# Streaming of the attention weights and late FFN parameters moved from the sync queue to the ScalarE queue, with the FFN load waits regrouped

A Trainium2 kernel in raw Bass, reviewed for correctness before it was run.

## The reference

~~~python
import numpy as np
import jax
import jax.numpy as jnp
def _softmax(x, axis=-1):
    return jax.nn.softmax(x, axis=axis)
def _gelu(x):
    return jax.nn.gelu(x, approximate=True)
def _silu(x):
    return jax.nn.silu(x)
def _sigmoid(x):
    return jax.nn.sigmoid(x)
def _layernorm(x, axis=-1, eps=1e-05):
    m = jnp.mean(x, axis=axis, keepdims=True)
    v = jnp.var(x, axis=axis, keepdims=True)
    return (x - m) / jnp.sqrt(v + eps)
def _scatter_add(tgt, idx, src, axis=0):
    return tgt.at[idx].add(src)
def _segment_sum(src, seg, n):
    return jax.ops.segment_sum(src, seg, n)
kernel_name = 'mk_adaln_d1_jaxref_r8_c57417'
def setup_inputs(seed: int=0):
    np.random.seed(seed)
    _w = jnp.asarray
    def _L0_attn_setup():
        import jax, jax.numpy as jnp
        import numpy as np
        BLOCK = 32
        NUM_HEADS = 16
        HEAD_DIM = 128
        FP4_GRID = jnp.array([0.0, 0.5, 1.0, 1.5, 2.0, 3.0, 4.0, 6.0], dtype=jnp.float32)
        def quantize_to_mxfp4(w, block_size=BLOCK):
            D, F = w.shape
            blocks = w.reshape(D // block_size, block_size, F)
            amax = jnp.max(jnp.abs(blocks), axis=1)
            e = jnp.floor(jnp.log2(jnp.maximum(amax, 1e-12) / 6.0))
            scale = jnp.exp2(e)
            v = blocks / scale[:, None, :]
            idx = jnp.argmin(jnp.abs(jnp.abs(v)[..., None] - FP4_GRID), axis=-1)
            codes = jnp.sign(v) * FP4_GRID[idx]
            return (codes.reshape(D, F).astype(jnp.float32), scale.astype(jnp.float32))
        def _mxfp4_matmul(x, codes, scales, block_size=BLOCK):
            w = codes * jnp.repeat(scales, block_size, axis=0)
            return x @ w
        key = jax.random.key(seed)
        ks = jax.random.split(key, 9)
        B, S, D = (2, 256, 256)
        feat = NUM_HEADS * HEAD_DIM
        x = jax.random.normal(ks[0], (B, S, D), dtype=jnp.float32)
        def make_w(k, din, dout):
            w = jax.random.normal(k, (din, dout), dtype=jnp.float32) * (1.0 / np.sqrt(din))
            return quantize_to_mxfp4(w, BLOCK)
        wq_codes, wq_scales = make_w(ks[1], D, feat)
        wk_codes, wk_scales = make_w(ks[2], D, feat)
        wv_codes, wv_scales = make_w(ks[3], D, feat)
        wo_codes, wo_scales = make_w(ks[4], feat, D)
        bq = jnp.zeros((feat,), jnp.float32)
        bk = jnp.zeros((feat,), jnp.float32)
        bv = jnp.zeros((feat,), jnp.float32)
        bo = jnp.zeros((D,), jnp.float32)
        return {'x': x, 'wq_codes': wq_codes, 'wq_scales': wq_scales, 'bq': bq, 'wk_codes': wk_codes, 'wk_scales': wk_scales, 'bk': bk, 'wv_codes': wv_codes, 'wv_scales': wv_scales, 'bv': bv, 'wo_codes': wo_codes, 'wo_scales': wo_scales, 'bo': bo}
    _L0_attn_in = _L0_attn_setup()
    def _L0_ffn_setup():
        import jax, jax.numpy as jnp
        import numpy as np
        B_, S_, H_, O_ = (4, 256, 256, 256)
        E_, R_ = (8, 16)
        LORA_ALPHA = 16.0
        key = jax.random.key(seed)
        ks = jax.random.split(key, 5)
        x = jax.random.normal(ks[0], (B_, S_, H_), dtype=jnp.float32)
        W = jax.random.normal(ks[1], (O_, H_), dtype=jnp.float32) * 0.02
        gate_w = jax.random.normal(ks[2], (E_, H_), dtype=jnp.float32) * 0.02
        A = jax.random.normal(ks[3], (E_, R_, H_), dtype=jnp.float32) * 0.02
        B = jax.random.normal(ks[4], (E_, O_, R_), dtype=jnp.float32) * 0.02
        return {'x': x, 'W': W, 'gate_w': gate_w, 'A': A, 'B': B}
    _L0_ffn_in = _L0_ffn_setup()
    _L0_c = _w((lambda *s: np.random.randn(*s).astype(np.float32) * 0.05)(4, 256))
    _L0_wmod = _w((lambda *s: np.random.randn(*s).astype(np.float32) * 0.05)(256, 6 * 256) * 256 ** (-0.5))
    _d = {'L0_attn_x': _L0_attn_in['x'], 'L0_attn_wq_codes': _L0_attn_in['wq_codes'], 'L0_attn_wq_scales': _L0_attn_in['wq_scales'], 'L0_attn_bq': _L0_attn_in['bq'], 'L0_attn_wk_codes': _L0_attn_in['wk_codes'], 'L0_attn_wk_scales': _L0_attn_in['wk_scales'], 'L0_attn_bk': _L0_attn_in['bk'], 'L0_attn_wv_codes': _L0_attn_in['wv_codes'], 'L0_attn_wv_scales': _L0_attn_in['wv_scales'], 'L0_attn_bv': _L0_attn_in['bv'], 'L0_attn_wo_codes': _L0_attn_in['wo_codes'], 'L0_attn_wo_scales': _L0_attn_in['wo_scales'], 'L0_attn_bo': _L0_attn_in['bo'], 'L0_ffn_W': _L0_ffn_in['W'], 'L0_ffn_gate_w': _L0_ffn_in['gate_w'], 'L0_ffn_A': _L0_ffn_in['A'], 'L0_ffn_B': _L0_ffn_in['B'], 'L0_c': _L0_c, 'L0_wmod': _L0_wmod}
    _x0 = _d['L0_attn_x']
    _d['L0_attn_x'] = jax.random.normal(jax.random.fold_in(jax.random.key(seed), 1), (4, 512, 256), dtype=_x0.dtype)
    del _x0
    return _d
def reference(L0_attn_x, L0_attn_wq_codes, L0_attn_wq_scales, L0_attn_bq, L0_attn_wk_codes, L0_attn_wk_scales, L0_attn_bk, L0_attn_wv_codes, L0_attn_wv_scales, L0_attn_bv, L0_attn_wo_codes, L0_attn_wo_scales, L0_attn_bo, L0_ffn_W, L0_ffn_gate_w, L0_ffn_A, L0_ffn_B, L0_c, L0_wmod):
    def _L0_attn_ref(x, wq_codes, wq_scales, bq, wk_codes, wk_scales, bk, wv_codes, wv_scales, bv, wo_codes, wo_scales, bo):
        import jax, jax.numpy as jnp
        import numpy as np
        BLOCK = 32
        NUM_HEADS = 16
        HEAD_DIM = 128
        FP4_GRID = jnp.array([0.0, 0.5, 1.0, 1.5, 2.0, 3.0, 4.0, 6.0], dtype=jnp.float32)
        def quantize_to_mxfp4(w, block_size=BLOCK):
            D, F = w.shape
            blocks = w.reshape(D // block_size, block_size, F)
            amax = jnp.max(jnp.abs(blocks), axis=1)
            e = jnp.floor(jnp.log2(jnp.maximum(amax, 1e-12) / 6.0))
            scale = jnp.exp2(e)
            v = blocks / scale[:, None, :]
            idx = jnp.argmin(jnp.abs(jnp.abs(v)[..., None] - FP4_GRID), axis=-1)
            codes = jnp.sign(v) * FP4_GRID[idx]
            return (codes.reshape(D, F).astype(jnp.float32), scale.astype(jnp.float32))
        def _mxfp4_matmul(x, codes, scales, block_size=BLOCK):
            w = codes * jnp.repeat(scales, block_size, axis=0)
            return x @ w
        B, S, D = x.shape
        q = _mxfp4_matmul(x, wq_codes, wq_scales) + bq
        k = _mxfp4_matmul(x, wk_codes, wk_scales) + bk
        v = _mxfp4_matmul(x, wv_codes, wv_scales) + bv
        q = q.reshape(B, S, NUM_HEADS, HEAD_DIM)
        k = k.reshape(B, S, NUM_HEADS, HEAD_DIM)
        v = v.reshape(B, S, NUM_HEADS, HEAD_DIM)
        scores = jnp.einsum('bqhd,bkhd->bhqk', q, k) / jnp.sqrt(jnp.float32(HEAD_DIM))
        attn = jax.nn.softmax(scores, axis=-1)
        out = jnp.einsum('bhqk,bkhd->bqhd', attn, v).reshape(B, S, NUM_HEADS * HEAD_DIM)
        return _mxfp4_matmul(out, wo_codes, wo_scales) + bo
    def _L0_ffn_ref(x, W, gate_w, A, B):
        import jax, jax.numpy as jnp
        import numpy as np
        B_, S_, H_, O_ = (4, 256, 256, 256)
        E_, R_ = (8, 16)
        LORA_ALPHA = 16.0
        bsz, seq, hid = x.shape
        E = gate_w.shape[0]
        x_flat = x.reshape(-1, hid)
        out = x_flat @ W.T
        logits = x_flat @ gate_w.T
        probs = jax.nn.softmax(logits, axis=-1)
        topk_w, topk_idx = jax.lax.top_k(probs, 2)
        topk_w = topk_w / jnp.sum(topk_w, axis=-1, keepdims=True)
        onehot = jax.nn.one_hot(topk_idx, E, dtype=x.dtype)
        wmat = jnp.einsum('tk,tke->te', topk_w, onehot) * LORA_ALPHA
        h = jnp.einsum('th,erh->etr', x_flat, A)
        hw = h * wmat.T[:, :, None]
        lora = jnp.einsum('etr,eor->to', hw, B)
        return (out + lora).reshape(bsz, seq, -1)
    x = L0_attn_x
    mod = (_silu(L0_c) @ L0_wmod).reshape(L0_c.shape[0], 6, 1, -1)
    sa, ca, ga, sb, cb, gb = (mod[:, 0], mod[:, 1], mod[:, 2], mod[:, 3], mod[:, 4], mod[:, 5])
    ga = (2 * (ga >= 0) - 1) * jnp.maximum(jnp.abs(ga), 0.25)
    gb = (2 * (gb >= 0) - 1) * jnp.maximum(jnp.abs(gb), 0.25)
    h = _layernorm(x, axis=-1) * (1 + ca) + sa
    x = x + ga * _L0_attn_ref(h, L0_attn_wq_codes, L0_attn_wq_scales, L0_attn_bq, L0_attn_wk_codes, L0_attn_wk_scales, L0_attn_bk, L0_attn_wv_codes, L0_attn_wv_scales, L0_attn_bv, L0_attn_wo_codes, L0_attn_wo_scales, L0_attn_bo)
    h = _layernorm(x, axis=-1) * (1 + cb) + sb
    x = x + gb * _L0_ffn_ref(h, L0_ffn_W, L0_ffn_gate_w, L0_ffn_A, L0_ffn_B)
    return x
_drawn_inputs = setup_inputs
def setup_inputs(seed=0):
    import zlib
    import numpy as np
    out = dict(_drawn_inputs(seed))
    spreads = {'L0_attn_bq': (0.0, 0.8),
     'L0_attn_bk': (0.0, 2.0),
     'L0_attn_bv': (0.0, 1.65),
     'L0_attn_bo': (0.0, 2.0)}
    factors = {'L0_attn_wq_codes': 3.465,
     'L0_attn_wq_scales': 8.0,
     'L0_attn_wk_codes': 3.484,
     'L0_attn_wk_scales': 8.0,
     'L0_attn_wv_codes': 2.944,
     'L0_attn_wv_scales': 8.0,
     'L0_attn_wo_scales': 5.008,
     'L0_ffn_W': 8.0,
     'L0_ffn_gate_w': 8.0,
     'L0_ffn_A': 8.0,
     'L0_ffn_B': 8.0}
    for name, (base, spread) in spreads.items():
        noise = np.random.default_rng([zlib.crc32(name.encode()), seed]).standard_normal(out[name].shape)
        drawn = base * np.exp(spread * noise) if base else spread * noise
        out[name] = jnp.asarray(drawn.astype(out[name].dtype))
    for name, factor in factors.items():
        out[name] = (out[name] * factor).astype(out[name].dtype)
    return out
~~~

## The kernel before

This version passed the check below.

Parts that the change does not touch are left out, as marked.

~~~python
import concourse.bass as bass
from concourse import mybir
from contextlib import ExitStack
def kernel_body(
    nc: bass.Bass,
    x: bass.AP,
    wq_codes: bass.AP,
    wq_scales: bass.AP,
    bq: bass.AP,
    wk_codes: bass.AP,
    wk_scales: bass.AP,
    bk: bass.AP,
    wv_codes: bass.AP,
    wv_scales: bass.AP,
    bv: bass.AP,
    wo_codes: bass.AP,
    wo_scales: bass.AP,
    bo: bass.AP,
    ffn_w: bass.AP,
    gate_w: bass.AP,
    lora_a: bass.AP,
    lora_b: bass.AP,
# ... lines 23 to 25 left out
):
    f32 = mybir.dt.float32
    f32r = mybir.dt.float32r
    ALU = mybir.AluOpType
    ACT = mybir.ActivationFunctionType
    AX = mybir.AxisListType
    B, S, D = x.shape
    FEAT = wq_codes.shape[1]
    HD = 128
    P = 128
    PAIRS = FEAT // (2 * HD)
    PW = 2 * HD
    DC = D // P
    QT = S // P
    BLK = D // wq_scales.shape[0]
    NB = P // BLK
    SPB = 2
    SPP = SPB * B
    EXP, RANK = lora_a.shape[0], lora_a.shape[1]
    ER = EXP * RANK
    O = ffn_w.shape[0]
    LORA_ALPHA = 16.0
    EPS = 1e-5
    MODS = wmod.shape[1] // P
    SA, CA, GA, SB, CB, GB = (DC * i for i in range(6))
    NT = B * QT
    SCORE_SCALE = float(HD) ** -0.5
    assert D == 256 and S == 512 and ER == P and B == 4
    with ExitStack() as ctx:
        def sb(name, shape, dt=f32):
            return ctx.enter_context(nc.sbuf_tensor(name, shape, dt))
        def sem(name):
            return ctx.enter_context(nc.semaphore(name))
# ... lines 59 to 77 left out
        G = P // 32
# ... lines 79 to 84 left out
        NH = FEAT // P
        VECS = 3 * NH + DC
# ... lines 87 to 93 left out
        c_silu = sb("c_silu", [P, B * DC])
        modT = sb("modT", [P, MODS, B])
        ga_bo = sb("ga_bo", [P, DC, B])
        gb_row = sb("gb_row", [P, B, D])
# ... lines 98 to 103 left out
        one = ones[:, 0]
        wmod_2 = stage[:, 0:4].rearrange("p i n -> p (i n)").rearrange("p (c n) -> p c n", c=DC)
        w_raw = stage[:, 4].rearrange("p (c d) -> p c d", c=O // P)
        a_raw = stage[:, 5, 0:D]
        g_raw = stage[0:EXP, 5, D:2 * D]
        b_raw = stage[:, 6, 0:O].rearrange("p (c e r) -> p c e r", c=O // P, e=EXP)
        guard = sb("guard", [P, 2, 2, DC, B])
        lora = pT32[:, 0].rearrange("p a i k q -> p (a i k q)").rearrange("p (t n) -> p t n", n=ER)
# ... lines 112 to 120 left out
        GROUPS = 2
        GT = NT // GROUPS
# ... lines 123 to 130 left out
        def bank(name):
            return ctx.enter_context(nc.psum_tensor(name, [P, S], f32))
# ... lines 133 to 138 left out
        ident_0, ident_ok, iota_ok, half_ok = (sem(n) for n in ("ident_0", "ident_ok", "iota_ok", "half_ok"))
        ld_c, c_tr, ld_vec, vec_tr, vec_ok, ld_wmod, ld_wmod2, ld_ffn = (
            sem(n) for n in ("ld_c", "c_tr", "ld_vec", "vec_tr", "vec_ok", "ld_wmod", "ld_wmod2", "ld_ffn"))
        ld_x_first = sem("ld_x_first")
        ld_x = [sem(f"ld_x{b}") for b in range(B)]
        ld_w = {m: sem(f"ld_w{m}") for m in "qkvo"}
        c_exped, silu_step, mod_mm, mod_ok = (sem(n) for n in ("c_exped", "silu_step", "mod_mm", "mod_ok"))
        mod2_mm, guard_step, guard_ok, gbb_mm, gbb_ok = (
            sem(n) for n in ("mod2_mm", "guard_step", "guard_ok", "gbb_mm", "gbb_ok"))
        silu_ok = sem("silu_ok")
        bias_ok = sem("bias_ok")
        ffn_tr, ffn_ev = sem("ffn_tr"), sem("ffn_ev")
        ln_step, ln_var, ln_rstd, z_ok = (sem(n) for n in ("ln_step", "ln_var", "ln_rstd", "z_ok"))
        h_tr, h_ev, h_hi, h_lo = (sem(n) for n in ("h_tr", "h_ev", "h_hi", "h_lo"))
        w_prod = {m: sem(f"w{m}_prod") for m in "qkvo"}
        wq_scaled = sem("wq_scaled")
        w_hi_ok = {m: sem(f"w{m}_hi_ok") for m in "qkvo"}
        w_ok = {m: sem(f"w{m}_ok") for m in "qkvo"}
        q_mm, q_hi_ok, q_ok = sem("q_mm"), sem("q_hi_ok"), sem("q_ok")
        k_mm, k_hi_ok, k_ok = sem("k_mm"), sem("k_hi_ok"), sem("k_ok")
        v_mm, v_ok = sem("v_mm"), sem("v_ok")
        s_mm, max_ok, exp_ok, inv_ok, prob_ok = (sem(n) for n in ("s_mm", "max_ok", "exp_ok", "inv_ok", "prob_ok"))
        pB_ok = sem("pB_ok")
        p_land = [sem("p_land_even"), sem("p_land_odd")]
        o_mm, o_hi_ok, o_ok = sem("o_mm"), sem("o_hi_ok"), sem("o_ok")
        y_zero, y_mm, y_ok = sem("y_zero"), sem("y_mm"), sem("y_ok")
        yg_ok = [sem(f"yg_ok{b}") for b in range(B)]
        x1_tr, x1_ok, z2_tr, z2_ev = (sem(n) for n in ("x1_tr", "x1_ok", "z2_tr", "z2_ev"))
        ag_mm, router_step, margin_ok, e2_ok, f_mm = (sem(n) for n in ("ag_mm", "router_step", "margin_ok", "e2_ok", "f_mm"))
        ag_ev, wmat_ok, wg_ok = sem("ag_ev"), sem("wmat_ok"), [sem(f"wg_ok{b}") for b in range(B)]
        ga_bo_ok = sem("ga_bo_ok")
        hw_ok, hw_tr, hwT_ok, res_ok, stored = (sem(n) for n in ("hw_ok", "hw_tr", "hwT_ok", "res_ok", "stored"))
        CODES = dict(q=wq_codes, k=wk_codes, v=wv_codes, o=wo_codes)
        SCALES = dict(q=wq_scales, k=wk_scales, v=wv_scales, o=wo_scales)
        LDW = 16 * 3
        INPUT_AT = {1: 2, 3: 3}
        def batch_of(s):
            return (s % SPP) // SPB
        def tokens(b):
            return slice(b * S, (b + 1) * S)
        def ag_view(u):
            return (qv_ps, ky_ps)[u][:, 0:2 * (ER + EXP)].rearrange("p (t n) -> p t n", t=2)
        def hwT_bank(b):
            return (*score_ps[0:2], *o_ps)[b]
        MOVED = 16 * G * G
        def landed(p, s):
            return MOVED * (SPP // 2) * p + MOVED * (s // 2 + 1)
        def flat(v):
            return v.rearrange("p i k q -> p (i k q)")
        def turned(par, kt):
            return pT32[:, par, :, :, kt, :].rearrange("p a i q -> p i a q")
        block = ctx.enter_context(nc.Block())
        @block.sync
        def _(sp):
            sp.dma_start(c_raw[:, :], cond.rearrange("b (c p) -> (b c) p", p=P)).then_inc(ld_c, 16)
            first = x[0].rearrange("(t p) d -> p t d", p=P)
            sp.dma_start(x_nat[:, 0:2], first[:, 0:2]).then_inc(ld_x_first, 16)
            sp.dma_start(x_nat[:, 2:QT], first[:, 2:QT]).then_inc(ld_x[0], 16)
            cols = wmod.rearrange("(c p) n -> p c n", p=P)
            sp.dma_start(wmod_1, cols[:, :, 0:GA * P]).then_inc(ld_wmod, 16)
            def load_weights(m, p):
                if m == "o":
                    rows = CODES[m].rearrange("(h p) d -> p h d", p=P)
                    sp.dma_start(codes[m][:, :, :], rows[:, bass.ds(2 * p, 2), :]).then_inc(ld_w[m], 16)
                    for j in range(2):
                        start = 2 * NB * D * p + j * NB * D
                        src = bass.AP(SCALES[m].tensor, start, [[D, NB], [0, BLK], [1, D]])
                        sp.dma_start(scales[m][:, j], src).then_inc(ld_w[m], 16)
                    return
                cols = CODES[m].rearrange("(c p) f -> p c f", p=P)
                sp.dma_start(codes[m][:, :, :], cols[:, :, bass.ds(PW * p, PW)]).then_inc(ld_w[m], 16)
                for c in range(DC):
                    start = PW * p + c * NB * FEAT
                    src = bass.AP(SCALES[m].tensor, start, [[FEAT, NB], [0, BLK], [1, PW]])
                    sp.dma_start(scales[m][:, c], src).then_inc(ld_w[m], 16)
            for m in "qkv":
                load_weights(m, 0)
            for i, vec in enumerate((bq, bk, bv, bo)):
                sp.dma_start(vec_raw[i * NH:min((i + 1) * NH, VECS), :], vec.rearrange("(h p) -> h p", p=P)).then_inc(ld_vec, 16)
            for b in range(1, B):
                sp.dma_start(x_nat[:, b * QT:(b + 1) * QT], x[b].rearrange("(t p) d -> p t d", p=P)).then_inc(ld_x[b], 16)
            load_weights("o", 0)
            def next_weights(m, p):
                sp.wait_ge(w_ok[m], (1 if m == "v" else 2) * p)
                load_weights(m, p)
            def pair(p, first=False, last=False):
                for s in range(SPP):
                    n = SPP * p + s
                    par = s % 2
                    sp.wait_ge(pB_ok, QT * (n + 1))
                    for a in range(G):
                        for g in range(G):
                            sp.dma_start(flat(pT32[32 * g:32 * (g + 1), par, a]),
                                         flat(pB[32 * a:32 * (a + 1), par, g])).then_inc(p_land[par], 16)
                    if last:
                        if s == 0:
                            for m in "vqk":
                                sp.wait_ge(w_ok[m], (1 if m == "v" else 2) * PAIRS)
                            sp.dma_start(wmod_2, cols[:, :, GA * P:MODS * P]).then_inc(ld_wmod2, 16)
                            sp.dma_start(w_raw, ffn_w.rearrange("(c p) d -> p c d", p=P)).then_inc(ld_ffn, 16)
                        elif s == 1:
                            sp.dma_start(a_raw, lora_a.rearrange("e r d -> (e r) d")).then_inc(ld_ffn, 16)
                            sp.dma_start(g_raw, gate_w).then_inc(ld_ffn, 16)
                        elif s == 2:
                            sp.wait_ge(w_ok["o"], 2 * PAIRS)
                            for c in range(O // P):
                                sp.dma_start(b_raw[:, c], lora_b[:, c * P:(c + 1) * P, :].rearrange("e p r -> p e r")).then_inc(ld_ffn, 16)
                    elif s == 0:
                        next_weights("v", p + 1)
                        next_weights("q", p + 1)
                    elif s == 1:
                        next_weights("k", p + 1)
                    elif s == 2:
                        next_weights("o", p + 1)
            pair(0, first=True)
            with sp.Fori(1, PAIRS - 1) as p:
                pair(p)
            pair(PAIRS - 1, last=True)
            for i in range(2 * B):
                sp.wait_ge(res_ok, i + 1)
                rows = out[i // 2, (i % 2) * 2 * P:(i % 2 + 1) * 2 * P, :].rearrange("(t p) d -> p t d", p=P)
                sp.dma_start(rows, x_nat[:, 2 * i:2 * i + 2]).then_inc(stored, 16)
            sp.wait_ge(stored, 16 * 2 * B)
        @block.gpsimd
        def _(pool):
            pool.memset(ident[:, :], 0.0).then_inc(ident_0, 1)
            pool.wait_ge(ident_0, 1)
            pool.affine_select(out=ident[:, :], in_=ident[:, :], compare_op=ALU.not_equal, fill=1.0,
                               base=0, pattern=[[-1, P]], channel_multiplier=1).then_inc(ident_ok, 1)
            pool.memset(minus_half[:, :], -0.5).then_inc(half_ok, 1)
            pool.memset(ones[:, :, :], 1.0).then_inc(half_ok, 1)
            for e in range(EXP):
                pool.memset(iota8[:, :, e:e + 1], float(e)).then_inc(iota_ok, 1)
            for c in range(DC):
                pool.memset(yT[:, c, tokens(B - 1)], 0.0).then_inc(y_zero, 1)
            pool.wait_ge(half_ok, 2)
            def inverse_std(i):
                pool.wait_ge(ln_var, i + 1)
                pool.tensor_tensor(rstd[:, i % B], var_eps[:, i % B], minus_half[:, :].to_broadcast([P, QT]),
                                   ALU.pow).then_inc(ln_rstd, 1)
            def product(m, p):
                pool.wait_ge(ld_w[m], LDW * (p + 1))
                if m == "q":
                    pool.wait_ge(wq_scaled, p + 1)
                pool.tensor_tensor(w32[m][:, :, :], codes[m][:, :, :], scales[m][:, :, :], ALU.mult).then_inc(w_prod[m], 1)
            def parts(m, p, j):
                if m == "v":
                    cut, done = (slice(None), slice(None), slice(None)), p
                elif m == "o":
                    cut, done = (slice(None), j, slice(None)), 2 * p + j
                else:
                    cut, done = (slice(None), slice(None), slice(j * HD, (j + 1) * HD)), 2 * p + j
                pool.wait_ge(w_prod[m], p + 1)
                pool.tensor_tensor(w_hi[m][cut], w32[m][cut], one[:, 0:1].to_broadcast([P, PW]) if m == "o" else ones[:, 0:1].to_broadcast([P, 2, HD if m in "qk" else PW]), ALU.mult).then_inc(w_hi_ok[m], 1)
                pool.wait_ge(w_hi_ok[m], done + 1)
                pool.tensor_tensor(w_lo[m][cut], w32[m][cut], w_hi[m][cut].bitcast(f32), ALU.subtract).then_inc(w_ok[m], 1)
            inverse_std(0)
            for m in "qv":
                product(m, 0)
                for j in range(1 if m == "v" else 2):
                    parts(m, 0, j)
            inverse_std(1)
            def gate(b):
                pool.wait_ge(y_ok, DC * (SPP * (PAIRS - 1) + SPB * (b + 1)))
                pool.wait_ge(guard_ok, 1)
                for c in range(DC):
                    pool.tensor_scalar(yT[:, c, tokens(b)], yT[:, c, tokens(b)], bo_sb[:, c:c + 1],
                                       modT[:, GA + c, b:b + 1], ALU.add, ALU.mult).then_inc(yg_ok[b], 1)
            def times_gb(b):
                pool.wait_ge(ffn_ev, 3)
                pool.wait_ge(gbb_ok, b // 2 + 1)
                pool.tensor_tensor(w_gb[b], wT[:, :, :], gb_row[:, b:b + 1].to_broadcast([P, DC, O]), ALU.mult).then_inc(wg_ok[b], 1)
                pool.tensor_tensor(b_gb[b], bT[:, :], gb_row[:, b], ALU.mult).then_inc(wg_ok[b], 1)
            def pair(p, first=False, last=False):
                for s in range(SPP):
                    n = SPP * p + s
                    for i in range(QT):
                        pool.wait_ge(inv_ok, QT * n + i + 1)
                        pool.tensor_tensor(prob[:, i], prob[:, i], inv_sum[:, i:i + 1].to_broadcast([P, S]),
                                           ALU.mult).then_inc(prob_ok, 1)
                    if first and s in INPUT_AT:
                        inverse_std(INPUT_AT[s])
                    if s < 2:
                        if s == 0:
                            product("o", p)
                        if not first:
                            pool.wait_ge(y_mm, DC * (n - 1))
                        parts("o", p, s)
                    elif not last:
                        if s < 5:
                            product("vqk"[s - 2], p + 1)
                        elif s == 6:
                            pool.wait_ge(v_mm, n + 2)
                            parts("v", p + 1, 0)
                        else:
                            pool.wait_ge(k_mm, n + 2 if s == 5 else n + 1)
                            parts("q", p + 1, s // 6)
                            parts("k", p + 1, s // 6)
# ... lines 337 to 342 left out
            N = SPP * PAIRS
# ... lines 344 to 352 left out
            for b in range(B):
# ... lines 354 to 356 left out
                weights = wmat[:, b * QT:(b + 1) * QT].rearrange("p t e -> p (t e)")
                pool.tensor_tensor(rows, rows, weights.unsqueeze(2).to_broadcast([P, QT * EXP, RANK]), ALU.mult).then_inc(hw_ok, 1)
        @block.scalar
        def _(act):
            act.wait_ge(c_tr, 1)
            act.activation(c_exp[:, :], o_ps[0][:, 0:B * DC], ACT.Exp, scale=-1.0).then_inc(c_exped, 1)
            def scale_codes(p):
                act.wait_ge(ld_w["q"], LDW * (p + 1))
                act.activation(codes["q"][:, :, :], codes["q"][:, :, :], ACT.Copy, scale=SCORE_SCALE).then_inc(wq_scaled, 1)
            scale_codes(0)
            act.wait_ge(mod_mm, 1)
# ... lines 368 to 396 left out
            def mod_columns(first, count):
                return ky_ps[:, first * B:(first + count) * B].rearrange("p (j b) -> p j b", b=B)
            def gated(b):
                act.wait_ge(y_ok, DC * SPP * PAIRS)
                act.wait_ge(ga_bo_ok, DC)
                for c in range(DC):
                    act.activation(yT[:, c, tokens(b)], yT[:, c, tokens(b)], ACT.Identity, bias=ga_bo[:, c, b:b + 1],
                                   scale=modT[:, GA + c, b:b + 1]).then_inc(yg_ok[b], 1)
            q_high(1, 0)
            k_high(1, 0)
            v_out(1, 0, 0)
            def pair(p, first=False, last=False):
                for s in range(SPP):
                    n = SPP * p + s
                    start, end = first and s == 0, last and s == SPP - 1
                    early = first and s < 2
                    if not early:
                        o_high(n - 1, s % 2)
                    if s == 1:
                        if not early:
                            act.wait_ge(o_hi_ok, n - 1)
                        act.activation(bias_now[:, 2], bias[:, 2, bass.ds(2 * p, 2)], ACT.Copy).then_inc(bias_ok, 1)
                        act.wait_ge(bias_ok, 2 * p + 2)
                    for i in range(QT):
                        act.wait_ge(max_ok, QT * n + i + 1)
                        if not start:
                            act.wait_ge(pB_ok, QT * (n - 1) + i + 1)
                        act.activation(prob[:, i], score_ps[i][:, :], ACT.Exp, bias=neg_max[:, i:i + 1],
                                       accum_out=row_sum[:, i:i + 1]).then_inc(exp_ok, 1)
                        if first and s - 1 in INPUT_AT and i < DC:
                            input_high(INPUT_AT[s - 1], i, score_ps[2:4])
                    if last and s == 3:
                        act.wait_ge(mod2_mm, 1)
                        act.activation(modT[:, GA:CB], mod_columns(0, CB - GA), ACT.Copy).then_inc(mod_ok, 1)
                        act.activation(modT[:, CB:GB], mod_columns(CB - GA, DC), ACT.Copy, bias=1.0).then_inc(mod_ok, 1)
                        act.activation(modT[:, GB:GB + DC], mod_columns(GB - GA, DC), ACT.Copy).then_inc(mod_ok, 1)
                    if last and s == 4:
                        act.wait_ge(ffn_tr, 1)
                        act.activation(wT[:, :, :], ky_ps[:, :].rearrange("p (c o) -> p c o", c=DC), ACT.Copy).then_inc(ffn_ev, 1)
                    if last and s == 5:
                        act.wait_ge(ffn_tr, 2)
                        act.activation(agT[:, :, :], ky_ps[:, 0:DC * (ER + EXP)].rearrange("p (c o) -> p c o", c=DC),
                                       ACT.Copy).then_inc(ffn_ev, 1)
                    if last and s == 6:
                        act.wait_ge(ffn_tr, 3)
                        act.activation(bT[:, :], ky_ps[:, 0:O], ACT.Copy).then_inc(ffn_ev, 1)
                    if end:
                        for i in range(2):
                            act.wait_ge(gbb_mm, i + 1)
                            act.activation(gb_row[:, 2 * i:2 * i + 2], (ky_ps, qv_ps)[i][:, :].rearrange("p (b d) -> p b d", b=2),
                                           ACT.Copy).then_inc(gbb_ok, 1)
                    if not end:
                        q_high(n + 2, (s + 1) % 2)
                        k_high(n + 2, (s + 1) % 2)
                    if start:
                        for c in range(DC):
                            input_high(1, c, o_ps)
                    if not end:
                        v_out(n + 2, batch_of(s + 1) % 2, (s + 1) % 2)
                    if s == SPP - 2 and not last:
                        act.wait_ge(k_hi_ok, n + 2)
                        act.activation(bias_now[:, 0:2], bias[:, 0:2, bass.ds(2 * p + 2, 2)], ACT.Copy).then_inc(bias_ok, 1)
                        act.wait_ge(bias_ok, 2 * p + 3)
                    if s == 2 and not last:
                        scale_codes(p + 1)
            pair(0, first=True)
            with act.Fori(1, PAIRS - 1) as p:
                pair(p)
            pair(PAIRS - 1, last=True)
            N = SPP * PAIRS
            def ffn_input_out(b):
                for c in range(DC):
                    act.wait_ge(z2_tr, DC * b + c + 1)
                    act.activation(h2T[b][:, c], score_ps[c][:, :], ACT.Identity, bias=modT[:, SB + c, b:b + 1],
                                   scale=modT[:, CB + c, b:b + 1]).then_inc(z2_ev, 1)
            def lora_out(b):
                for u in range(2):
                    act.wait_ge(ag_mm, 2 * b + u + 1)
                    t = b * QT + 2 * u
                    act.activation(lora[:, t:t + 2], ag_view(u)[:, :, 0:ER], ACT.Copy).then_inc(ag_ev, 1)
                    act.activation(logit[:, t:t + 2], ag_view(u)[:, :, ER:ER + EXP], ACT.Copy).then_inc(ag_ev, 1)
            def odds(g):
                act.wait_ge(margin_ok, g + 1)
                act.activation(top[:, 4], top[:, 3], ACT.Exp).then_inc(e2_ok, 1)
            def weighted_lora_out(b):
                act.wait_ge(hw_tr, b + 1)
                act.activation(hwT[b], hwT_bank(b)[:, :], ACT.Copy).then_inc(hwT_ok, 1)
            act.wait_ge(mod_ok, 5)
            o_high(N - 1, 0)
            ffn_input_out(0)
            lora_out(0)
            ffn_input_out(1)
# ... lines 489 to 502 left out
        def _(dve):
# ... lines 504 to 538 left out
            def magnitude_guard():
# ... lines 540 to 550 left out
                for c in range(DC):
                    dve.tensor_scalar(ga_bo[:, c], modT[:, GA + c], bo_sb[:, c:c + 1], None, ALU.mult).then_inc(ga_bo_ok, 1)
            for t in range(QT):
                if t % 2 == 0:
# ... lines 555 to 557 left out
            normalise(0)
            dve.wait_ge(ld_w["k"], LDW)
            wk = (codes["k"], scales["k"], w32["k"])
            dve.tensor_tensor(wk[2], wk[0], wk[1], ALU.mult).then_inc(w_prod["k"], 1)
            dve.wait_ge(w_prod["k"], 1)
            dve.tensor_copy(w_hi["k"][:, :, :], wk[2]).then_inc(w_hi_ok["k"], 2)
            dve.wait_ge(w_hi_ok["k"], 2)
            dve.tensor_tensor(w_lo["k"][:, :, :], wk[2], w_hi["k"][:, :, :].bitcast(f32), ALU.subtract).then_inc(w_ok["k"], 2)
            for c in range(DC):
                input_lo(0, c)
# ... lines 568 to 607 left out
            def ffn_rows(b):
                if b >= 2:
                    dve.wait_ge(z2_tr, DC * (b - 1))
                normalise(B + b)
            def pair(p, first=False, last=False):
                for s in range(SPP):
                    n = SPP * p + s
# ... lines 615 to 684 left out
            N = SPP * PAIRS
# ... lines 686 to 703 left out
            def wide(v):
                return v.unsqueeze(2).to_broadcast([P, GT, EXP])
            def first_greatest(src, most, hot):
                chain(dve.tensor_reduce(most, src[:, :, :], AX.X, ALU.max))
                chain(dve.tensor_tensor(cand[:, :, :], src[:, :, :], wide(most), ALU.is_equal))
# ... lines 709 to 737 left out
        def _(pe):
            def three(dst, a, b_, first, last):
                (a_hi, a_lo), (b_hi, b_lo) = a, b_
                pe.matmul(dst, a_hi, b_hi, start=first, stop=False)
# ... lines 742 to 745 left out
            pe.transpose(o_ps[0][:, 0:B * DC], c_raw[:, :], ident[0:B * DC, 0:B * DC]).then_inc(c_tr, 1)
            pe.wait_ge(ld_wmod, 16)
            pe.wait_ge(silu_ok, 1)
            silu = c_silu[:, :].rearrange("p (b c) -> p c b", c=DC)
            for j in range(SA, GA):
                for c in range(DC):
                    ins = pe.matmul(ky_ps[:, j * B:(j + 1) * B], wmod_1[:, c, j * P:(j + 1) * P], silu[:, c],
                                    start=(c == 0), stop=(c == DC - 1))
            ins.then_inc(mod_mm, 1)
# ... lines 755 to 763 left out
            def project(dst, m, j, b):
                for c in range(DC):
                    cut = (slice(None), c, slice(j * HD, (j + 1) * HD))
                    ins = three(dst[:, :], (w_hi[m][cut], w_lo[m][cut]),
                                (hT_hi[:, c, tokens(b)], hT_lo[:, c, tokens(b)]), c == 0, c == DC - 1)
                return ins
            def project_v(b, half):
                for t in range(2):
                    first = b * S + (2 * half + t) * P
                    for c in range(DC):
                        cut = (slice(None), c, slice(first, first + P))
                        ins = three(qv_ps[:, t * PW:(t + 1) * PW], (hT_hi[cut], hT_lo[cut]),
                                    (w_hi["v"][:, c], w_lo["v"][:, c]), c == 0, c == DC - 1)
                return ins
            pe.wait_ge(h_lo, DC)
            pe.wait_ge(w_ok["q"], 1)
            project(qv_ps, "q", 0, 0).then_inc(q_mm, 1)
            pe.wait_ge(w_ok["k"], 1)
            pe.wait_ge(mod_ok, 2)
            project(ky_ps, "k", 0, 0).then_inc(k_mm, 1)
            pe.wait_ge(w_ok["v"], 1)
            pe.wait_ge(q_ok, 1)
            project_v(0, 0).then_inc(v_mm, 1)
# ... lines 787 to 793 left out
                cut = (slice(None), j, slice(c * P, (c + 1) * P))
                three(bank[:, :], (w_hi["o"][cut], w_lo["o"][cut]), (o_hi[:, :], o_lo[:, :]), True, True).then_inc(y_mm, 1)
            def modulation_columns():
                pe.wait_ge(ld_wmod2, 16)
                for j in range(MODS - GA):
                    for c in range(DC):
                        ins = pe.matmul(ky_ps[:, j * B:(j + 1) * B], wmod_2[:, c, j * P:(j + 1) * P], silu[:, c],
                                        start=(c == 0), stop=(c == DC - 1))
                ins.then_inc(mod2_mm, 1)
            def rows_of_y(b):
                pe.wait_ge(yg_ok[b], DC)
                for u in range(2):
                    if b == 1 or (b == 3 and u):
                        pe.wait_ge(x1_ok, 2 * (b - 1) + u + 1)
                    for t in range(2):
                        for c in range(DC):
                            first = b * S + (2 * u + t) * P
                            ins = pe.transpose(x1_banks[b][u][:, t * D + c * P:t * D + (c + 1) * P], yT[:, c, first:first + P], ident[:, :])
                    ins.then_inc(x1_tr, 1)
            def gb_everywhere(i):
                for b in range(2):
                    for c in range(DC):
                        at = b * D + c * P
                        ins = pe.matmul((ky_ps, qv_ps)[i][:, at:at + P], modT[:, GB + c, 2 * i + b:2 * i + b + 1].to_broadcast([P, P]),
                                        ident[:, :], start=True, stop=True)
                ins.then_inc(gbb_mm, 1)
            def ffn_dense_weights():
                pe.wait_ge(ld_ffn, 16 * (3 + O // P))
                for c in range(DC):
                    for r in range(O // P):
                        ins = pe.transpose(ky_ps[:, c * O + r * P:c * O + (r + 1) * P], w_raw[:, r, c * P:(c + 1) * P], ident[:, :])
                ins.then_inc(ffn_tr, 1)
            def ffn_router_weights():
                for c in range(DC):
                    at = c * (ER + EXP)
                    pe.transpose(ky_ps[:, at:at + ER], a_raw[:, c * P:(c + 1) * P], ident[:, :])
                    ins = pe.transpose(ky_ps[:, at + ER:at + ER + EXP], g_raw[:, c * P:(c + 1) * P], ident[0:EXP, 0:EXP])
                ins.then_inc(ffn_tr, 1)
            def ffn_lora_weights():
                for r in range(O // P):
                    ins = pe.transpose(ky_ps[:, r * P:(r + 1) * P], b_raw[:, r].rearrange("p e r -> p (e r)"), ident[:, :])
                ins.then_inc(ffn_tr, 1)
            def pair(p, first=False, last=False):
                for s in range(SPP):
                    n = SPP * p + s
                    nxt = (s + 1) % SPP
                    start, end = first and s == 0, last and s == SPP - 1
                    early = first and s < 2
                    pe.wait_ge(q_ok, n + 1)
                    pe.wait_ge(k_ok, n + 1)
                    for i in range(QT):
                        if not start:
                            pe.wait_ge(exp_ok, QT * (n - 1) + i + 1)
                        if i >= 2 and not (first and s < 3):
                            pe.wait_ge(y_ok, DC * (n - 3) + i - 1)
                        if i >= 2 and first and s - 1 in INPUT_AT:
                            pe.wait_ge(h_hi, DC * INPUT_AT[s - 1] + i - 1)
                        cut = (slice(None), slice(i * P, (i + 1) * P))
                        three(score_ps[i][:, :], (q_hi[cut], q_lo[cut]), (k_hi[:, :], k_lo[:, :]),
                              True, True).then_inc(s_mm, 1)
                    if end:
                        pe.wait_ge(gbb_ok, 2)
                        rows_of_y(0)
                    if not end:
                        if first:
                            pe.wait_ge(h_lo, DC * (batch_of(nxt) + 1 if nxt else B))
                        if s == SPP - 1 or s == 0:
                            pe.wait_ge(w_ok["q"], 2 * p + (3 if s else 2))
                        pe.wait_ge(v_ok, n + 1)
                        project(qv_ps, "q", nxt % 2, batch_of(nxt)).then_inc(q_mm, 1)
                        if s == SPP - 1 or s == 0:
                            pe.wait_ge(w_ok["k"], 2 * p + (3 if s else 2))
                        if last and s == 3:
                            pe.wait_ge(mod_ok, 5)
                        if last and 3 < s < 7:
                            pe.wait_ge(ffn_ev, s - 3)
                        project(ky_ps, "k", nxt % 2, batch_of(nxt)).then_inc(k_mm, 1)
                    if start:
                        pe.wait_ge(vec_ok, 2)
                        transpose_input(1, o_ps)
                    if not early:
                        pe.wait_ge(o_ok, n - 1)
                        if s == 2 or s == 3:
                            pe.wait_ge(w_ok["o"], 2 * p + s - 1)
                        for c in range(DC):
                            pe.wait_ge(exp_ok, QT * n + c + 3)
                            out_project(c, s % 2, y_ps[c])
                    if end:
                        rows_of_y(1)
                    if not end:
                        if s == SPP - 1:
                            pe.wait_ge(w_ok["v"], p + 2)
                        pe.wait_ge(q_ok, n + 2)
                        project_v(batch_of(nxt), nxt % 2).then_inc(v_mm, 1)
                    if not start:
                        pe.wait_ge(v_ok, n + s % 2)
                        if first and s == 1:
                            pe.wait_ge(h_hi, DC * 2)
                        if not (first and s < 3):
                            pe.wait_ge(o_ok, n - 2)
                        weighted(batch_of(s - 1) % 2, (s - 1) % 2, (s - 1) % 2, landed(p, s - 1))
                    if first and s in INPUT_AT:
                        pe.wait_ge(exp_ok, QT * (n + 1))
                        if s >= 2:
                            pe.wait_ge(y_ok, DC * (n - 1))
                        transpose_input(INPUT_AT[s], score_ps[2:4])
                    if last and 2 <= s < SPP - 1:
                        pe.wait_ge(k_ok, n + 2)
                        if s == 2:
                            modulation_columns()
                        elif s == 3:
                            ffn_dense_weights()
                        elif s == 4:
                            ffn_router_weights()
                        elif s == 5:
                            ffn_lora_weights()
                        else:
# ... lines 911 to 918 left out
            N = SPP * PAIRS
# ... lines 920 to 999 left out
_INS = ["L0_attn_x", "L0_attn_wq_codes", "L0_attn_wq_scales", "L0_attn_bq", "L0_attn_wk_codes", "L0_attn_wk_scales",
        "L0_attn_bk", "L0_attn_wv_codes", "L0_attn_wv_scales", "L0_attn_bv", "L0_attn_wo_codes", "L0_attn_wo_scales",
        "L0_attn_bo", "L0_ffn_W", "L0_ffn_gate_w", "L0_ffn_A", "L0_ffn_B", "L0_c", "L0_wmod"]
_OUTS = [((4, 512, 256), "float32")]
def kernel(**inputs):
# ... lines 1005 to 1010 left out
    for name in _INS:
        a = _np.ascontiguousarray(inputs[name])
        arrays[f"in_{name}_dram"] = a
        args.append(nc.dram_tensor(f"in_{name}_dram", a.shape, _mybir.dt.from_np(a.dtype), kind="ExternalInput").ap())
    for i, (shape, dtype) in enumerate(_OUTS):
        dt = _mybir.dt.from_np(_np.dtype(dtype))
        args.append(nc.dram_tensor(f"out_{i}_dram", shape, dt, kind="ExternalOutput").ap())
# ... lines 1018 to 1022 left out
~~~

## The change

The sync queue should carry only the probability-block moves inside the pair loop, so that weight prefetches and their waits no longer sit between those moves. `load_weights` becomes a helper that takes a queue, and ScalarE issues the next pair's v, q, k and o loads at the ends of steps 0 to 3. ScalarE has already consumed projections made from the current v, q and k weights, so most explicit waits on `w_ok` are dropped. In the last pair ScalarE also issues the modulation and FFN loads, and TensorE waits for the dense and router weights first and for the LoRA B weights only when it needs them.

~~~diff
--- before.py
+++ after.py
@@ -167,8 +167,9 @@
         ag_mm, router_step, margin_ok, e2_ok, f_mm = (sem(n) for n in ("ag_mm", "router_step", "margin_ok", "e2_ok", "f_mm"))
         ag_ev, wmat_ok, wg_ok = sem("ag_ev"), sem("wmat_ok"), [sem(f"wg_ok{b}") for b in range(B)]
         ga_bo_ok = sem("ga_bo_ok")
         hw_ok, hw_tr, hwT_ok, res_ok, stored = (sem(n) for n in ("hw_ok", "hw_tr", "hwT_ok", "res_ok", "stored"))
+        mod_cols = wmod.rearrange("(c p) n -> p c n", p=P)
         CODES = dict(q=wq_codes, k=wk_codes, v=wv_codes, o=wo_codes)
         SCALES = dict(q=wq_scales, k=wk_scales, v=wv_scales, o=wo_scales)
         LDW = 16 * 3
         INPUT_AT = {1: 2, 3: 3}
@@ -186,42 +187,38 @@
         def flat(v):
             return v.rearrange("p i k q -> p (i k q)")
         def turned(par, kt):
             return pT32[:, par, :, :, kt, :].rearrange("p a i q -> p i a q")
+        def load_weights(queue, m, p):
+            if m == "o":
+                rows = CODES[m].rearrange("(h p) d -> p h d", p=P)
+                queue.dma_start(codes[m][:, :, :], rows[:, bass.ds(2 * p, 2), :]).then_inc(ld_w[m], 16)
+                for j in range(2):
+                    start = 2 * NB * D * p + j * NB * D
+                    src = bass.AP(SCALES[m].tensor, start, [[D, NB], [0, BLK], [1, D]])
+                    queue.dma_start(scales[m][:, j], src).then_inc(ld_w[m], 16)
+                return
+            cols = CODES[m].rearrange("(c p) f -> p c f", p=P)
+            queue.dma_start(codes[m][:, :, :], cols[:, :, bass.ds(PW * p, PW)]).then_inc(ld_w[m], 16)
+            for c in range(DC):
+                start = PW * p + c * NB * FEAT
+                src = bass.AP(SCALES[m].tensor, start, [[FEAT, NB], [0, BLK], [1, PW]])
+                queue.dma_start(scales[m][:, c], src).then_inc(ld_w[m], 16)
         block = ctx.enter_context(nc.Block())
         @block.sync
         def _(sp):
             sp.dma_start(c_raw[:, :], cond.rearrange("b (c p) -> (b c) p", p=P)).then_inc(ld_c, 16)
             first = x[0].rearrange("(t p) d -> p t d", p=P)
             sp.dma_start(x_nat[:, 0:2], first[:, 0:2]).then_inc(ld_x_first, 16)
             sp.dma_start(x_nat[:, 2:QT], first[:, 2:QT]).then_inc(ld_x[0], 16)
-            cols = wmod.rearrange("(c p) n -> p c n", p=P)
-            sp.dma_start(wmod_1, cols[:, :, 0:GA * P]).then_inc(ld_wmod, 16)
-            def load_weights(m, p):
-                if m == "o":
-                    rows = CODES[m].rearrange("(h p) d -> p h d", p=P)
-                    sp.dma_start(codes[m][:, :, :], rows[:, bass.ds(2 * p, 2), :]).then_inc(ld_w[m], 16)
-                    for j in range(2):
-                        start = 2 * NB * D * p + j * NB * D
-                        src = bass.AP(SCALES[m].tensor, start, [[D, NB], [0, BLK], [1, D]])
-                        sp.dma_start(scales[m][:, j], src).then_inc(ld_w[m], 16)
-                    return
-                cols = CODES[m].rearrange("(c p) f -> p c f", p=P)
-                sp.dma_start(codes[m][:, :, :], cols[:, :, bass.ds(PW * p, PW)]).then_inc(ld_w[m], 16)
-                for c in range(DC):
-                    start = PW * p + c * NB * FEAT
-                    src = bass.AP(SCALES[m].tensor, start, [[FEAT, NB], [0, BLK], [1, PW]])
-                    sp.dma_start(scales[m][:, c], src).then_inc(ld_w[m], 16)
+            sp.dma_start(wmod_1, mod_cols[:, :, 0:GA * P]).then_inc(ld_wmod, 16)
             for m in "qkv":
-                load_weights(m, 0)
+                load_weights(sp, m, 0)
             for i, vec in enumerate((bq, bk, bv, bo)):
                 sp.dma_start(vec_raw[i * NH:min((i + 1) * NH, VECS), :], vec.rearrange("(h p) -> h p", p=P)).then_inc(ld_vec, 16)
             for b in range(1, B):
                 sp.dma_start(x_nat[:, b * QT:(b + 1) * QT], x[b].rearrange("(t p) d -> p t d", p=P)).then_inc(ld_x[b], 16)
-            load_weights("o", 0)
-            def next_weights(m, p):
-                sp.wait_ge(w_ok[m], (1 if m == "v" else 2) * p)
-                load_weights(m, p)
+            load_weights(sp, "o", 0)
             def pair(p, first=False, last=False):
                 for s in range(SPP):
                     n = SPP * p + s
                     par = s % 2
@@ -229,28 +226,8 @@
                     for a in range(G):
                         for g in range(G):
                             sp.dma_start(flat(pT32[32 * g:32 * (g + 1), par, a]),
                                          flat(pB[32 * a:32 * (a + 1), par, g])).then_inc(p_land[par], 16)
-                    if last:
-                        if s == 0:
-                            for m in "vqk":
-                                sp.wait_ge(w_ok[m], (1 if m == "v" else 2) * PAIRS)
-                            sp.dma_start(wmod_2, cols[:, :, GA * P:MODS * P]).then_inc(ld_wmod2, 16)
-                            sp.dma_start(w_raw, ffn_w.rearrange("(c p) d -> p c d", p=P)).then_inc(ld_ffn, 16)
-                        elif s == 1:
-                            sp.dma_start(a_raw, lora_a.rearrange("e r d -> (e r) d")).then_inc(ld_ffn, 16)
-                            sp.dma_start(g_raw, gate_w).then_inc(ld_ffn, 16)
-                        elif s == 2:
-                            sp.wait_ge(w_ok["o"], 2 * PAIRS)
-                            for c in range(O // P):
-                                sp.dma_start(b_raw[:, c], lora_b[:, c * P:(c + 1) * P, :].rearrange("e p r -> p e r")).then_inc(ld_ffn, 16)
-                    elif s == 0:
-                        next_weights("v", p + 1)
-                        next_weights("q", p + 1)
-                    elif s == 1:
-                        next_weights("k", p + 1)
-                    elif s == 2:
-                        next_weights("o", p + 1)
             pair(0, first=True)
             with sp.Fori(1, PAIRS - 1) as p:
                 pair(p)
             pair(PAIRS - 1, last=True)
@@ -456,10 +433,25 @@
                     if s == SPP - 2 and not last:
                         act.wait_ge(k_hi_ok, n + 2)
                         act.activation(bias_now[:, 0:2], bias[:, 0:2, bass.ds(2 * p + 2, 2)], ACT.Copy).then_inc(bias_ok, 1)
                         act.wait_ge(bias_ok, 2 * p + 3)
-                    if s == 2 and not last:
-                        scale_codes(p + 1)
+                    if not last and s < 4:
+                        m = "vqko"[s]
+                        if s == 3:
+                            act.wait_ge(w_ok[m], 2 * p + 2)
+                        load_weights(act, m, p + 1)
+                        if s == 2:
+                            scale_codes(p + 1)
+                    if last and s == 0:
+                        act.dma_start(wmod_2, mod_cols[:, :, GA * P:MODS * P]).then_inc(ld_wmod2, 16)
+                        act.dma_start(w_raw, ffn_w.rearrange("(c p) d -> p c d", p=P)).then_inc(ld_ffn, 16)
+                    if last and s == 1:
+                        act.dma_start(a_raw, lora_a.rearrange("e r d -> (e r) d")).then_inc(ld_ffn, 16)
+                        act.dma_start(g_raw, gate_w).then_inc(ld_ffn, 16)
+                    if last and s == 3:
+                        act.wait_ge(w_ok["o"], 2 * PAIRS)
+                        for c in range(O // P):
+                            act.dma_start(b_raw[:, c], lora_b[:, c * P:(c + 1) * P, :].rearrange("e p r -> p e r")).then_inc(ld_ffn, 16)
             pair(0, first=True)
             with act.Fori(1, PAIRS - 1) as p:
                 pair(p)
             pair(PAIRS - 1, last=True)
@@ -817,9 +809,9 @@
                         ins = pe.matmul((ky_ps, qv_ps)[i][:, at:at + P], modT[:, GB + c, 2 * i + b:2 * i + b + 1].to_broadcast([P, P]),
                                         ident[:, :], start=True, stop=True)
                 ins.then_inc(gbb_mm, 1)
             def ffn_dense_weights():
-                pe.wait_ge(ld_ffn, 16 * (3 + O // P))
+                pe.wait_ge(ld_ffn, 16 * 3)
                 for c in range(DC):
                     for r in range(O // P):
                         ins = pe.transpose(ky_ps[:, c * O + r * P:c * O + (r + 1) * P], w_raw[:, r, c * P:(c + 1) * P], ident[:, :])
                 ins.then_inc(ffn_tr, 1)
@@ -829,8 +821,9 @@
                     pe.transpose(ky_ps[:, at:at + ER], a_raw[:, c * P:(c + 1) * P], ident[:, :])
                     ins = pe.transpose(ky_ps[:, at + ER:at + ER + EXP], g_raw[:, c * P:(c + 1) * P], ident[0:EXP, 0:EXP])
                 ins.then_inc(ffn_tr, 1)
             def ffn_lora_weights():
+                pe.wait_ge(ld_ffn, 16 * (3 + O // P))
                 for r in range(O // P):
                     ins = pe.transpose(ky_ps[:, r * P:(r + 1) * P], b_raw[:, r].rearrange("p e r -> p (e r)"), ident[:, :])
                 ins.then_inc(ffn_tr, 1)
             def pair(p, first=False, last=False):
~~~

## The check

The check is the build for the chip, then a run in the instruction-level simulator with its race detector on. The run must end, and the outputs must be finite and agree with the reference within bounds. The ways it can end:

A. it passes
B. a data race: two accesses to the same memory (SBUF, PSUM or DRAM) that nothing orders, a PSUM bank conflict among them
C. a semaphore race: a wait that different increments can meet, or an increment or clear that is not ordered with a wait and can change what the wait sees
D. deadlock or hang: instructions wait on each other for ever, whether the build finds the cycle, the simulator stops, or the run times out
E. NaN or inf turns up in an output or on the way
F. wrong values: finite, but they differ from the reference by more than the check allows
G. a read of memory that was never written or still holds another tile's data, or an access out of bounds
H. the build refuses the kernel: no space, an operand or instruction that the hardware rules do not allow, or a check of the builder such as low-precision accumulation
I. the chip stops the program with an error

## The review, before the run

Sizes: PAIRS = 8, SPP = 8, DC = 2, O // P = 2, LDW = 48.

**Reuse of the v, q and k staging (the waits that were dropped).**
- v: the load at the end of step 0 overwrites what Pool's `product("v", p)` read. Pool's `w_ok["v"]` reaches p+1, TensorE waits for that before `project_v`, and `v_mm` releases ScalarE's `v_out`. That runs in the previous pair's step 7, or as `v_out(1, 0, 0)` when p = 0. Ordered.
- q: the load comes at the end of step 1. TensorE waited for `w_ok["q"]` of 2p+2 in step 0, and `q_high(n + 2, ...)` must follow `q_mm`. The in-place `scale_codes(p)` is ordered through `wq_scaled`, Pool's product and the same chain.
- k: the same chain runs through `k_mm`. In pair 0 the reader is VectorE, which adds 2 to `w_ok["k"]` after its product.
- o: the explicit `act.wait_ge(w_ok[m], 2 * p + 2)` covers it.

The bodies of `q_high`, `k_high` and `v_out` are not shown. They read the projection banks, so they must wait on these counts.

**`ld_w` counts.** Each load adds 48. Pair p+1's load is issued only after pair p's wait for 48(p+1) was met and its data used, so mixing queues on this semaphore is safe.

**Deadlock.**
- Pool's products in steps 2, 3 and 4 need loads issued at the ends of ScalarE steps 0, 1 and 2.
- `scale_codes(p + 1)` in step 2 needs the q load from step 1.
- The o wait in step 3 needs Pool's step 1, which needs `y_mm` and exponentials no later than step 1. No cycle.
- In the last pair `ld_wmod2` is issued at step 0 and used at step 2. The B loads are issued at step 3 and needed at step 5.

**Stage overlays.** `wmod_2`, `w_raw`, `a_raw` and `g_raw` go out at the ends of steps 0 and 1. By then ScalarE has followed both halves of q and k and all of v. `b_raw` waits for `w_ok["o"]` of 16. The memory reuse is safe.

**SP.** The removed waits were not what protects `pT32`. Its reuse follows `pB_ok`, the exponentials and the score matmuls, which come after TensorE read the older block.

**`ld_ffn`: the place that deserves the least trust.** Five DMAs add 16 each to one semaphore: `w_raw`, `a_raw`, `g_raw` and two for `b_raw`, 80 in all. The old wait asked for all 80, which only one set of increments can give. The new `ffn_dense_weights` asks for `16 * 3` = 48 and takes it to mean the first three.

That holds only if the B loads start after this wait is met, or after the first three have landed. ScalarE waits for neither. In step 3 it passes `q_high`, `k_high`, `v_out` and `w_ok["o"]`, then issues both B loads. The TensorE increments behind those calls come from the step-3 projections, which precede `weighted(...)`, the `k_ok` wait and then the `ld_ffn` wait. ScalarE first waits on `ffn_tr` in step 4, which is too late.

So 16 from `w_raw`, 0 from `a_raw` and 32 from B also make 48, as do partial counts. The Trainium skill's page "DMA: Bandwidth & Descriptors" says that completion is not FIFO per issuing engine and that DMAs in flight together should not share a semaphore. Being on one ScalarE queue therefore does not close this.

In practice the first three were issued two or three steps earlier and will have landed, so values should be right. A detector that reasons by ordering still sees B increments unordered with a wait for 48. The kernel otherwise separates such DMAs: `ld_x_first`, one `ld_x` per batch, and even and odd `p_land`. `ffn_router_weights` leans on the same wait, having none of its own. The later wait for 80 is sound.

**Build and numerics.** Access patterns, shapes and dtypes are unchanged. Dynamic offsets now use ScalarE's loop register, which already serves `bass.ds` and waits there. HWDGE accepts plain copies from ScalarE. Arithmetic is unchanged.

Chances: A 20%, B 7%, C 65%, D 3%, E 0.5%, F 1%, G 1%, H 2%, I 0.5%.

Forecast: C

## The result

The version failed with a semaphore race.

~~~text
SemaphoreRace: Activation (I-1702) increments semaphore 111:ld_ffn from 48 to 64 and is not ordered after PE (I-4737)'s wait for it >= 48, which can be met by Activation (I-1631) (incremented it to 16), Activation (I-1655) (incremented it to 32), Activation (I-1656) (incremented it to 48) and also by Activation (I-1655) (incremented it to 32), Activation (I-1656) (incremented it to 48) and this update: on hardware the wait may pass after either.
~~~

## The repair

A later version passed the same check. Against the failing version:

~~~diff
--- before.py
+++ after.py
@@ -133,19 +133,19 @@
         score_ps = [bank(f"score{i}") for i in range(QT)]
         qv_ps, ky_ps = bank("qv"), bank("ky")
         o_ps = [bank("o_even"), bank("o_odd")]
         y_ps = score_ps[2:4]
         f_banks = [*o_ps, *score_ps[2:4], qv_ps, ky_ps, *score_ps[0:2]]
         x1_banks = [(qv_ps, ky_ps), (qv_ps, ky_ps), score_ps[2:4], score_ps[2:4]]
         ident_0, ident_ok, iota_ok, half_ok = (sem(n) for n in ("ident_0", "ident_ok", "iota_ok", "half_ok"))
         ld_c, c_tr, ld_vec, vec_tr, vec_ok, ld_wmod, ld_wmod2, ld_ffn = (
             sem(n) for n in ("ld_c", "c_tr", "ld_vec", "vec_tr", "vec_ok", "ld_wmod", "ld_wmod2", "ld_ffn"))
-        ld_x_first = sem("ld_x_first")
+        ld_x_first, ld_b = sem("ld_x_first"), sem("ld_b")
         ld_x = [sem(f"ld_x{b}") for b in range(B)]
         ld_w = {m: sem(f"ld_w{m}") for m in "qkvo"}
         c_exped, silu_step, mod_mm, mod_ok = (sem(n) for n in ("c_exped", "silu_step", "mod_mm", "mod_ok"))
         mod2_mm, guard_step, guard_ok, gbb_mm, gbb_ok = (
             sem(n) for n in ("mod2_mm", "guard_step", "guard_ok", "gbb_mm", "gbb_ok"))
         silu_ok = sem("silu_ok")
         bias_ok = sem("bias_ok")
         ffn_tr, ffn_ev = sem("ffn_tr"), sem("ffn_ev")
         ln_step, ln_var, ln_rstd, z_ok = (sem(n) for n in ("ln_step", "ln_var", "ln_rstd", "z_ok"))
@@ -444,19 +444,19 @@
                     if last and s == 0:
                         act.dma_start(wmod_2, mod_cols[:, :, GA * P:MODS * P]).then_inc(ld_wmod2, 16)
                         act.dma_start(w_raw, ffn_w.rearrange("(c p) d -> p c d", p=P)).then_inc(ld_ffn, 16)
                     if last and s == 1:
                         act.dma_start(a_raw, lora_a.rearrange("e r d -> (e r) d")).then_inc(ld_ffn, 16)
                         act.dma_start(g_raw, gate_w).then_inc(ld_ffn, 16)
                     if last and s == 3:
                         act.wait_ge(w_ok["o"], 2 * PAIRS)
                         for c in range(O // P):
-                            act.dma_start(b_raw[:, c], lora_b[:, c * P:(c + 1) * P, :].rearrange("e p r -> p e r")).then_inc(ld_ffn, 16)
+                            act.dma_start(b_raw[:, c], lora_b[:, c * P:(c + 1) * P, :].rearrange("e p r -> p e r")).then_inc(ld_b, 16)
             pair(0, first=True)
             with act.Fori(1, PAIRS - 1) as p:
                 pair(p)
             pair(PAIRS - 1, last=True)
             N = SPP * PAIRS
             def ffn_input_out(b):
                 for c in range(DC):
                     act.wait_ge(z2_tr, DC * b + c + 1)
                     act.activation(h2T[b][:, c], score_ps[c][:, :], ACT.Identity, bias=modT[:, SB + c, b:b + 1],
@@ -816,19 +816,19 @@
                         ins = pe.transpose(ky_ps[:, c * O + r * P:c * O + (r + 1) * P], w_raw[:, r, c * P:(c + 1) * P], ident[:, :])
                 ins.then_inc(ffn_tr, 1)
             def ffn_router_weights():
                 for c in range(DC):
                     at = c * (ER + EXP)
                     pe.transpose(ky_ps[:, at:at + ER], a_raw[:, c * P:(c + 1) * P], ident[:, :])
                     ins = pe.transpose(ky_ps[:, at + ER:at + ER + EXP], g_raw[:, c * P:(c + 1) * P], ident[0:EXP, 0:EXP])
                 ins.then_inc(ffn_tr, 1)
             def ffn_lora_weights():
-                pe.wait_ge(ld_ffn, 16 * (3 + O // P))
+                pe.wait_ge(ld_b, 16 * (O // P))
                 for r in range(O // P):
                     ins = pe.transpose(ky_ps[:, r * P:(r + 1) * P], b_raw[:, r].rearrange("p e r -> p (e r)"), ident[:, :])
                 ins.then_inc(ffn_tr, 1)
             def pair(p, first=False, last=False):
                 for s in range(SPP):
                     n = SPP * p + s
                     nxt = (s + 1) % SPP
                     start, end = first and s == 0, last and s == SPP - 1
                     early = first and s < 2
~~~

## Which parts matter

Each of these was run through the same check:

- only the part of the repair at lines 142 to 142 (from `ld_x_first = sem("ld_x_first")`) of the failing version: failed with a semaphore race, as before
- the repair without its part at lines 453 to 453 (from `act.dma_start(b_raw[:, c], lora_b[:, c * P:(c + 1) * P, :].rearrange("`) of the failing version: failed with a semaphore race, as before
- the repair without its part at lines 825 to 825 (from `pe.wait_ge(ld_ffn, 16 * (3 + O // P))`) of the failing version: deadlocked ("DeadlockException: Deadlock detected! / simulate(): machine quiescent with 21 timeline(s) still parked — deadlock: /   core 0 I-1000: parked on DeviceAcquire { device: Engine { engine: Pool, component: WAIT_STAGE }, role: OTHER, parts: DeviceParts { mask: 65535, mode: 0 } }")

## Why

**The fault.** The change split one wait into two thresholds but left five DMAs on one semaphore. In the last pair ScalarE adds 16 to `ld_ffn` for each of five loads: `w_raw` (step 0), `a_raw` and `g_raw` (step 1), and two `b_raw` loads (step 3, since `O // P` is 2). The total is 80.

The old wait in `ffn_dense_weights` asked for `16 * (3 + O // P)` = 80, which only all five can give. The new one asks for `16 * 3` = 48 and takes that to mean `w_raw`, `a_raw` and `g_raw`. Any three of the five loads add up to 48.

**Why nothing orders the B loads after the wait.** In step 3 TensorE issues the scores, the q and k projections, `project_v` and `weighted`. It then waits on `k_ok`, and only then waits for 48.

In the same step ScalarE passes `q_high`, `k_high` and `v_out`, waits for `w_ok["o"]`, which Pool completes from its step 1, and issues the B loads. None of this depends on TensorE having passed the `ld_ffn` wait. ScalarE first depends on that in step 4, through that step's scores and `act.wait_ge(ffn_tr, 1)`. Nor does ScalarE wait for the first three loads to land.

**The message.** It lists two ways to reach 48. One is the intended three loads, I-1631, I-1655 and I-1656. The other is I-1655, I-1656 and I-1702, which is a B load standing in for `w_raw`. The wait may pass after either.

**The repair.** It has three one-line parts:
- `ld_b` is declared.
- The B loads increment `ld_b`.
- `ffn_lora_weights` waits for `ld_b` at `16 * (O // P)` = 32.

After it, `ld_ffn` receives exactly 48, so its wait needs all three loads. `ld_b` receives exactly 32, so its wait needs both B loads. This is a cure: each wait now names the data it guards. `ffn_router_weights`, which has no wait of its own, is covered by the 48.

**What the runs of parts show.** The declaration alone left the race as it was. Without the new increment target the race also stayed, since the B loads still raised `ld_ffn`. Without the new wait the run deadlocked. TensorE's wait for 80 stands in step 5, while the only increments left on `ld_ffn` stand earlier in ScalarE's code, in steps 0 and 1, and stop at 48. No later instruction can meet that wait. So the increment and the wait must move together. The declaration was not left out in any run, but both other lines use its name.

The rest of the change did not have to be undone. Apart from the B loads' semaphore, the loads on ScalarE's queue, the dropped `w_ok` waits and the shared `ld_w` all stand unchanged in the version that passed.

**Not settled.** The count went from 48 to 64 at I-1702, so three increments had landed before it. The message does not show when the wait passed. Two other cures look possible from the code, neither run: asking for 80 in `ffn_dense_weights` again, or issuing the B loads after ScalarE's `ffn_tr` wait in step 4.

## On a chip

It could: the Trainium skill's page "DMA: Bandwidth & Descriptors" says completion is not FIFO per issuing engine and that DMAs in flight on one semaphore can fill each other's count, with stale reads seen on trn2. Here TensorE could transpose `w_raw`, or one step later `a_raw` or `g_raw`, before the bytes had landed, giving wrong FFN values with no error. By the code, the first three loads are issued two to three steps before the B loads, so the window would probably open rarely; no chip run is shown.

## The review in hindsight

The review was right and named the place. Two steps decided it. The first was counting every increment of `ld_ffn` (five loads, 80) against the new threshold of 48, and seeing that other subsets make 48 too. The second was tracing ScalarE's step 3 to show that `q_high`, `k_high`, `v_out` and `w_ok["o"]` need nothing that TensorE does after its `ld_ffn` wait, with the `ffn_tr` wait coming only in step 4.

It also refused two easy excuses: that the loads share one queue, and that the earlier ones would have landed long before.

Its example left out `a_raw` and, by its count, `g_raw`, whereas the tool's left out `w_raw`; both are subsets of the same kind. The ScalarE and TensorE reuse chains it closed for the v, q, k and o staging fit the later version, which passed with those lines unchanged.

## What to carry to other kernels

When a wait is lowered so that a consumer can start on part of a group of DMAs, count every increment that the semaphore can receive before that wait is known to have passed, not only the intended ones. If a later DMA can be issued before the wait is met and before the earlier ones have landed, it can stand in for an earlier one; issue order on one queue does not prevent that. Where that can happen, give each separately awaited group its own semaphore, as the repair did here, and move the increments and the wait together: moving only the increments deadlocked here, and moving only the wait left the race.
